# A change to a kernel

A Trainium2 kernel in raw Bass. Each change is traced through the code before it is run; then its result is given, and at the end why.

## The inputs

From the reference program:

~~~python
kernel_name = 'mk_adj_preln_d2_adj_r2_aa3cb6'
~~~

The reference program's inputs, by name, type and shape:

~~~text
x: float32 [128, 128, 128]
adj: float32 [128, 128]
L0_gnn_W1: float32 [128, 128]
L0_gnn_b1: float32 [128]
L0_gnn_W2: float32 [128, 128]
L0_gnn_b2: float32 [128]
L1_gnn_Wg0: float32 [128, 128]
L1_gnn_bg0: float32 [128]
L1_gnn_Wg1: float32 [128, 128]
L1_gnn_bg1: float32 [128]
L1_gnn_Wih: float32 [4, 512, 128]
L1_gnn_Whh: float32 [4, 512, 128]
L1_gnn_bih: float32 [4, 512]
L1_gnn_bhh: float32 [4, 512]
~~~

## The kernel

This version passes the check below. Parts that the changes do not touch are left out, as marked.

~~~python
from contextlib import ExitStack
import concourse.bass as bass
from concourse import mybir
F32 = mybir.dt.float32
ALU = mybir.AluOpType
ACT = mybir.ActivationFunctionType
AX_X = mybir.AxisListType.X
N = 128
F = 16
LEAF = 16
LEVELS = 4
SPLITS = [[64], [32, 96], [16, 48, 80, 112]]
LANES = 2 * LEVELS
QR_SWEEPS = 16
DEFLATE = 8.0 * 2.0 ** -24
QR_EPS2 = (2.0 ** -24) ** 2
TINY = 1e-30
REGULAR = 1e-12
REFINES = 3
BATCH, D = 128, 128
GB = 4
STREAMS = 4
ROUNDS = BATCH // (GB * STREAMS)
GW = GB * D
SKIPS = 4
LN_EPS = 1e-5
GATE_I, GATE_F, GATE_G, GATE_O = range(4)
TWIST = N // 2
HALF = GW // 2
GROUPS = BATCH // GB
RING = 8
FIRST = ROUNDS // 2 * STREAMS * GB
CELLS = [(1, 0, 0, N // 2), (1, 0, N // 2, N // 2)] + [(p, j, 0, N // p) for p in range(2, SKIPS + 1) for j in range(p)]
class Tally:
    def __init__(self, sem, base=0):
        self.sem, self.base, self.n = sem, base, 0
    def did(self, ins):
        ins.then_inc(self.sem, 1)
        self.n += 1
        return self.n
    def last(self, eng):
        eng.wait_ge(self.sem, self.base + self.n)
def build(nc, t_in, out):
    with ExitStack() as ctx:
        def sb(name, shape, dt=F32):
            return ctx.enter_context(nc.sbuf_tensor(name, shape, dt))
        def sem(name):
            return ctx.enter_context(nc.semaphore(name))
        banks = [ctx.enter_context(nc.psum_tensor(f"bank{i}", [128, 512], F32)) for i in range(8)]
# ... lines 50 to 57 left out
        A = sb("A", [N, N])
        uB = sb("uB", [N, 2, N])
        UC = sb("UC", [N, N, 3])
        Um = UC[:, :, 2]
        wB = sb("wB", [N, N])
        sc = sb("sc", [N, 64])
        h_neg = sb("h_neg", [N, 1])
        hB = sb("hB", [N, N])
        eB = sb("eB", [N, N])
        dB = sb("dB", [N, N])
        m = [sb(f"m{i}", [N, N]) for i in range(10)]
        PV = sb("PV", [N, 8 * GW])
        RC = sb("RC", [N, N * LANES])
        BIG = sb("BIG", [N, 8 * GW])
        leaf = sb("leaf", [N, 8 * LEAF + 64])
        half = sb("half", [N, 1])
        leaf3 = sb("leaf3", [N, 17 * LEAF])
        leaf2 = sb("leaf2", [N, 7 * LEAF])
        U = sb("U", [N, N])
        UT = sb("UT", [N, N])
        QT = sb("QT", [N, N])
        cnt = sb("cnt", [N, F])
        XG = sb("XG", [N, F])
        r32 = sb("r32", [N, F])
        r32b = sb("r32b", [N, F])
        D4 = sb("D4", [N, LEVELS, N])
        EV = sb("EV", [N, LEVELS, N])
        wrow = sb("wrow", [N, 6, N])
        V4 = sb("V4", [N, LEVELS, N])
        lam4 = sb("lam4", [N, LEVELS])
        X = sb("X", [N, BATCH, D])
        stats = sb("stats", [N, BATCH, 6])
        ln = sb("ln", [N, 4, BATCH])
        wT = sb("wT", [N, 2, SKIPS, 4 * D])
        adjT = sb("adjT", [N, N])
        bias_nat = sb("bias_nat", [4 * SKIPS, 2, D])
        ahead = sb("ahead", [N, STREAMS * GW])
        act_scratch = sb("act_scratch", [N, 1])
        bias = sb("bias", [N, 4 * SKIPS])
        W1, W2, Wg0, Wg1 = sb("W1", [N, D]), sb("W2", [N, D]), sb("Wg0", [N, D]), sb("Wg1", [N, D])
        b1 = sb("b1", [N, 1])
        b2B, bg0B, bg1B = sb("b2B", [N, D]), sb("bg0B", [N, D]), sb("bg1B", [N, D])
        G0 = sb("G0", [N, N])
        spare = sb("spare", [N, 16 * GW])
        w_nat = spare[:, 0:2 * SKIPS * 4 * D].rearrange("n (c p g h) -> n c p g h", c=2, p=SKIPS, g=4)
        X_CHUNKS = 4
# ... lines 104 to 116 left out
        def per_stream(name):
            return [sem(f"{name}{i}") for i in range(STREAMS)]
# ... lines 119 to 125 left out
        PARTS = sum(2 for _, j, _, _ in CELLS if j)
        MIX, LIN, ZED, CONV, CELL = range(5)
        TURN = CELL + len(CELLS)
        ORDER = [(LIN, i) for i in range(STREAMS)]             + [(n, i) for slot in range(ZED, TURN + 1) for pair, n in (((0, 1), slot), ((2, 3), slot - 1))
               for i in pair if n > LIN] + [(TURN + 1, i) for i in range(STREAMS)] + [(TURN, i) for i in (2, 3)]
        NORM_AT = [c for c, (p, j, _, _) in enumerate(CELLS) if p > 2 and j][:GB]
        adj_in = sem("adj_in")
        consts = sem("consts")
        v_ = sem("v_")
# ... lines 135 to 162 left out
        STEPS = N - 1
        ST, DEN, SGE1, SGE, K3, NHP, PT, R, ACOL = range(10, 19)
        MU = 8
        HUM, HU, HV, HG = range(20, 24)
        def two_sigma(k):
            return sc[:, 24 + k % 2:25 + k % 2]
        def sign(k):
            return sc[:, 26 + k % 2:27 + k % 2]
        def half_x(k):
            return sc[:, 28 + k % 2:29 + k % 2]
        def live(k):
            return slice(k + 1, N)
        def S_(i):
            return sc[:, i:i + 1]
        LP = slice(0, 1)
# ... lines 178 to 186 left out
        det, fresh, length, shrink, lift = (leaf3[LP, 11 * LEAF + c * (LEAF + 1):11 * LEAF + (c + 1) * (LEAF + 1)]
                                            for c in range(5))
# ... lines 189 to 199 left out
        QP = [ahead[:, (6 + c) * N:(7 + c) * N] for c in range(2)]
        QL = [ahead[:, (8 + c) * N:(9 + c) * N] for c in range(2)]
        DOUBLINGS = 6
        diag3 = BIG[:, 5 * GW:5 * GW + 3 * N]
        def squares_done(e):
            return 5 if e == 1 else 2 * e + 2
        def sum_done(e):
            return 2 * e + 5 if e < DOUBLINGS else 2 * DOUBLINGS + 4
        def powers_kept(e):
            return 6 if e == 1 else 3 * e + (2 if e < DOUBLINGS else 1)
        def sum_kept(e):
            return 2 if e == 0 else 3 * e + (6 if e < DOUBLINGS - 1 else 5 if e < DOUBLINGS else 3)
        def batches(v):
            return v.rearrange("p (b t) -> p b t", b=GB)
        def nodes(v):
            return v.rearrange("p (n b) -> p n b", b=GB)
        def window(v, p, j, w0, nw):
            first = w0 * p + j
            return nodes(v)[:, first:first + (nw - 1) * p + 1:p, :]
        bank = [[banks[2 * i + c % 2][:] for c in range(4)] for i in range(STREAMS)]
        def gate(i, q, T):
            return banks[2 * i + (q in (GATE_F, GATE_O))][:, HALF * (q in (GATE_G, GATE_O)):][:, 0:T]
        x_dram = t_in["x"].rearrange("b n d -> n b d")
        out_dram = out.rearrange("b n d -> n b d")
        STAT_LAG = 2
        def stat_at(k):
            return max(0, k - STAT_LAG) + sum(k > 10 * (e + 1) for e in range(BATCH - STEPS + STAT_LAG))
        @block.sync
        def _(sp):
# ... lines 229 to 237 left out
            for t, name in ((b2B, "L0_gnn_b2"), (bg0B, "L1_gnn_bg0"), (bg1B, "L1_gnn_bg1")):
                sp.dma_start(t[:], t_in[name].rearrange("(a d) -> a d", a=1).to_broadcast([N, D])).then_inc(weights_in, 16)
            sp.dma_start(b1[:], t_in["L0_gnn_b1"].rearrange("(d a) -> d a", a=1)).then_inc(weights_in, 16)
            for c, name in enumerate(("L1_gnn_bih", "L1_gnn_bhh")):
# ... lines 242 to 253 left out
        def _(pool):
# ... lines 255 to 272 left out
            S = lambda i, n=1: sg[:, i:i + n]
            PAR, NEG1, HALF, P_, OG = 0, 2, 4, 14, 18
            q = Tally(pool_q)
            def op(ins):
                q.did(ins)
                q.last(pool)
# ... lines 279 to 282 left out
            TT = nc.gpsimd.tensor_tensor
            TS = nc.gpsimd.tensor_scalar
            def go(ins):
                return q.did(ins)
            SQ, SE = pick[:, 1, 0:1], pick[:, 2, 0:1]
# ... lines 288 to 300 left out
            for k in range(QR_SWEEPS):
# ... lines 302 to 320 left out
                go(TS(S(OG), T0, 0.0, 2.0, ALU.is_ge, ALU.mult))
                pool.wait_ge(pool_q, n_p)
                op(TS(S(P_), S(P_), R_, TINY, ALU.add, ALU.add))
                op(TT(S(P_), S(P_), S(HALF), ALU.pow))
# ... lines 325 to 340 left out
                for i in range(1, LEAF):
# ... lines 342 to 349 left out
                    if i == 5:
                        go(TT(span8[:, 7:LEAF], span4[:, 7:LEAF], span4[:, 3:LEAF - 4], ALU.mult))
                    pool.wait_ge(pool_q, max(n_det, n_tail))
                n_len = go(TT(fresh[:, 1:], det[:, 1:], det[:, 1:], ALU.mult))
                go(TT(prod, det[:, 0:LEAF], det[:, 1:], ALU.mult))
# ... lines 355 to 380 left out
            nc.gpsimd.tensor_tensor(ln[:, 2, FIRST:BATCH], ln[:, 1, FIRST:BATCH],
                                    half[:].to_broadcast([N, BATCH - FIRST]), ALU.pow).then_inc(last_dev, 1)
        @block.scalar
        def _(act):
            act.wait_ge(rs_in, 1)
            nc.scalar.activation(m[5][:], m[4][:], ACT.Sqrt).then_inc(rs_out, 1)
            def x_statistics(b):
                total, lower, at = ln[:, 0, b:b + 1], ln[:, 3, b:b + 1], X[:, b, :]
                if b % (BATCH // X_CHUNKS) == 0:
                    act.wait_ge(x_in[b // (BATCH // X_CHUNKS)], 16)
                nc.scalar.activation(QP[0], at, ACT.Copy, accum_out=total).then_inc(stats_done, 1)
                act.wait_ge(stats_done, 3 * b + 1)
                nc.scalar.activation(lower, total, ACT.Copy, scale=-1.0 / D).then_inc(stats_done, 1)
                act.wait_ge(stats_done, 3 * b + 2)
                nc.scalar.activation(QP[1], at, ACT.Square, bias=lower,
                                     accum_out=ln[:, 1, b:b + 1]).then_inc(stats_done, 1)
            for k in range(STEPS):
# ... lines 398 to 400 left out
                nc.scalar.activation(half_x(k), banks[7][:, 0:1], ACT.Abs, scale=0.5).then_inc(sigma_ready, 1)
                nc.scalar.activation(S_(ST), banks[7][:, 1:2], ACT.Copy, bias=TINY).then_inc(sigma_ready, 1)
                act.wait_ge(a_ready, k + 1)
                nc.scalar.activation(S_(ACOL), A[:, t:t + 1], ACT.Copy, scale=below[:, t:t + 1]).then_inc(acol_ready, 1)
# ... lines 405 to 446 left out
            def turn_norm(g):
                for b in range(GB):
                    at = slice(g * GB + b, g * GB + b + 1)
                    ins = nc.scalar.activation(hs[g % STREAMS][:, b * D:(b + 1) * D], X[:, g * GB + b, :],
                                               ACT.Relu, bias=ln[:, 3, at], scale=ln[:, 2, at])
                ins.then_inc(normed, 1)
            def turn_keep(g):
                act.wait_ge(turned_h, g + 1)
                nc.scalar.activation(hT[g % 2], banks[g % 2][:], ACT.Copy).then_inc(h_kept, 1)
            def first_keep(g):
                act.wait_ge(first_ready, g + 1)
                nc.scalar.activation(X[:, g * GB:(g + 1) * GB, :], batches(banks[4 + g % 2][:]),
                                     ACT.Copy).then_inc(first_kept, 1)
# ... lines 460 to 468 left out
            def batch(it, i, b):
                return it * (STREAMS * GB) + (i * GB + b)
            def normalize(it, i, b, done):
                at = bass.ds(batch(it, i, b), 1)
                ins = nc.scalar.activation(hs[i][:, b * D:(b + 1) * D], X[:, at, :].rearrange("p b d -> p (b d)"),
                                           ACT.Relu, bias=ln[:, 3, at], scale=ln[:, 2, at])
                if b == GB - 1:
                    ins.then_inc(done[i], 1)
# ... lines 477 to 488 left out
            def gates(it, c, i, qs):
                p, j, _, nw = CELLS[c]
                T = GB * nw
                for q in qs:
                    if q == GATE_F and j == 0:
                        continue
                    at = (p - 1) * 4 + q
                    last = nc.scalar.activation(gate_out[q][i][:, 0:T], gate(i, q, T),
                                                ACT.Tanh if q == GATE_G else ACT.Sigmoid, bias=bias[:, at:at + 1])
                if q == GATE_F:
                    last.then_inc(acts_ready[i], 1)
            def cell_tanh(it, c, i):
                T = GB * CELLS[c][3]
                act.wait_ge(cell_ready[i], it * len(CELLS) + c + 1)
                nc.scalar.activation(tS[i][:, 0:T], cS[i][:, 0:T], ACT.Tanh).then_inc(tanh_ready[i], 1)
            def second_layer(it, more):
# ... lines 505 to 507 left out
                for n, i in ORDER:
# ... lines 509 to 512 left out
                    elif CELL <= n < TURN:
                        act.wait_ge(gates_ready[i], it * len(CELLS) + c + 1)
                        gates(it, c, i, (GATE_I, GATE_G, GATE_F))
                    if waiting:
# ... lines 517 to 530 left out
        B = [b[:, 0:N] for b in banks]
        M = [x[:] for x in m]
        @block.tensor
        def _(pe):
            n = [0]
            def mms(*jobs):
                n[0] += 1
                pe.wait_ge(to_pe, n[0])
                for j in jobs:
                    if len(j) == 2:
                        last = nc.tensor.transpose(j[0], j[1], ident[:, 0:N])
                    else:
                        last = nc.tensor.matmul(j[0], j[1], j[2], start=True, stop=True)
                last.then_inc(from_pe, 1)
# ... lines 545 to 571 left out
            for e in range(1, DOUBLINGS + 2):
                up, low = (QA, Q1) if e == 1 else (QP[(e - 1) % 2], QL[(e - 1) % 2])
                pe.wait_ge(q_act, powers_kept(e - 1) if e > 1 else 3)
                if e < DOUBLINGS:
                    nc.tensor.matmul(B[3], low, up, start=True, stop=True)
# ... lines 577 to 597 left out
            K = 4 * SKIPS
# ... lines 599 to 608 left out
            def turn(g):
                pe.wait_ge(normed, g + 1)
                if g >= 2:
                    pe.wait_ge(h_kept, g - 1)
                for b in range(GB):
                    last = nc.tensor.transpose(banks[g % 2][:, b * D:(b + 1) * D], hs[g % STREAMS][:, b * D:(b + 1) * D],
                                               ident[:, 0:N])
                last.then_inc(turned_h, 1)
            def first_product(g):
                pe.wait_ge(h_kept, g + 1)
                if g >= 2:
                    pe.wait_ge(first_kept, g - 1)
                for b in range(GB):
                    last = nc.tensor.matmul(banks[4 + g % 2][:, b * D:(b + 1) * D], hT[g % 2][:, b * D:(b + 1) * D], W1[:],
                                            start=True, stop=True)
                last.then_inc(first_ready, 1)
# ... lines 625 to 630 left out
            def also(*jobs):
                for j in jobs:
                    last = nc.tensor.matmul(j[0], j[1], j[2], start=True, stop=True)
                last.then_inc(from_pe, 1)
# ... lines 635 to 674 left out
            def mix(it, i, later):
                pe.wait_ge(h1_ready[i], it + 1)
                if later:
                    pe.wait_ge(acts_ready[i], it * len(CELLS))
                for b in range(GB):
                    last = nc.tensor.matmul(bank[i][0][:, b * N:(b + 1) * N], hs[i][:, b * D:(b + 1) * D], adjT[:],
                                            start=True, stop=True)
                last.then_inc(mix_ready[i], 1)
            def turn_back(it, i):
                pe.wait_ge(hidden_ready[i], it * len(CELLS) + len(CELLS))
                for b in range(GB):
                    last = nc.tensor.transpose(bank[i][1][:, b * D:(b + 1) * D], nodes(HS[i])[:, :, b],
                                               ident[:, 0:N])
                last.then_inc(turned_ready[i], 1)
            def lin(it, i):
                pe.wait_ge(mix_kept[i], it + 1)
                nc.tensor.matmul(bank[i][2], Wg0[:], mixS[i], start=True, stop=True).then_inc(lin_ready[i], 1)
            def zed(it, i):
                pe.wait_ge(y_ready[i], it + 1)
                for b in range(GB):
                    last = nc.tensor.matmul(bank[i][3][:, b * D:(b + 1) * D], yS[i][:, b * N:(b + 1) * N], Wg1[:],
                                            start=True, stop=True)
                last.then_inc(z_ready[i], 1)
            def conv(it, i):
                pe.wait_ge(z_kept[i], it + 1)
                for b in range(GB):
                    last = nc.tensor.matmul(bank[i][0][:, b * N:(b + 1) * N], zS[i][:, b * D:(b + 1) * D], adjT[:],
                                            start=True, stop=True)
                last.then_inc(conv_ready[i], 1)
            def cell(it, c, i):
                p, j, w0, nw = CELLS[c]
                T = GB * nw
# ... lines 707 to 710 left out
                elif j == 0:
                    pe.wait_ge(hidden_ready[i], it * len(CELLS) + c)
                else:
                    pe.wait_ge(tanh_ready[i], it * len(CELLS) + c)
                early = [q for q in todo if q in (GATE_I, GATE_F)]
                for q in early:
                    last = nc.tensor.matmul(gate(i, q, T), wT[:, 0, p - 1, q * D:(q + 1) * D], xt,
                                            start=True, stop=(j == 0))
                if j:
                    pe.wait_ge(hidden_ready[i], it * len(CELLS) + c)
                    for q in early:
                        last = nc.tensor.matmul(gate(i, q, T), wT[:, 1, p - 1, q * D:(q + 1) * D],
# ... lines 723 to 752 left out
        def _(dve):
            t = Tally(v_)
            V = nc.vector
            asked, answered = [0], [0]
            def op(ins):
                t.did(ins)
                t.last(dve)
            def ask(ins):
                ins.then_inc(to_pe, 1)
                asked[0] += 1
                answered[0] += 1
                dve.wait_ge(from_pe, answered[0])
            def S(i, n=1):
                return sc[:, i:i + n]
            def total(dst, a, b, alu=ALU.add, junk=None):
                op(V.tensor_tensor_reduce(out=(m[9][:] if junk is None else junk), in0=a, in1=b, scale=1.0, scalar=0.0,
                                          op0=ALU.mult, op1=alu, accum_out=dst))
            I = ident[:, 0:N]
# ... lines 771 to 782 left out
            op(V.tensor_scalar(M[3], M[1], 0.0, None, ALU.is_gt))
            V.tensor_scalar(M[4], M[1], TINY, None, ALU.max).then_inc(rs_in, 1)
            dve.wait_ge(rs_in, 1)
            dve.wait_ge(rs_out, 1)
# ... lines 787 to 803 left out
            def step(ins):
                h.did(ins)
                return h.n
            def householder(k, before):
# ... lines 808 to 829 left out
                n_mu = step(V.tensor_scalar(S(MU, 2), UC[:, k, 0:2], u_t, None, ALU.mult))
                dve.wait_ge(hv, n_h)
                dve.wait_ge(u_ready, k + 1)
                dve.wait_ge(acol_ready, k + 1)
# ... lines 834 to 858 left out
                following = prepare(k + 1) if k + 1 < STEPS else None
                dve.wait_ge(hv, max(n_a, n_wb))
                V.scalar_tensor_tensor(out=A[:, live(k)], in0=wB[:, live(k)], scalar=S(HU), in1=A[:, live(k)],
                                       op0=ALU.mult, op1=ALU.add).then_inc(a_ready, 1)
                return following
            def prepare(k):
                dve.wait_ge(x_ready, k + 1)
                n_sge1 = step(V.tensor_scalar(S(SGE1), ident[:, N:N + 1], 0.0, 0.5, ALU.is_ge, ALU.subtract))
                step(V.tensor_tensor(UC[:, k, 1:2], ident[:, N:N + 1], below[:, k + 1:k + 2], ALU.mult))
                dve.wait_ge(hv, n_sge1)
                return step(V.tensor_tensor(S(SGE), S(SGE1), ident[:, k + 1:k + 2], ALU.mult))
# ... lines 870 to 886 left out
            def go(ins):
                return t.did(ins)
            def tell(ins):
                ins.then_inc(to_pe, 1)
                asked[0] += 1
                answered[0] += 1
                return answered[0]
            def also():
                answered[0] += 1
                return answered[0]
            def hear(answer):
                dve.wait_ge(from_pe, answer)
            def told():
                dve.wait_ge(to_pe, asked[0])
            rows = tell(V.tensor_tensor(M[2], A[:], I, ALU.mult))
            op(V.scalar_tensor_tensor(out=QH, in0=hB[:], scalar=-1.0, in1=below[:, 0:N], op0=ALU.mult, op1=ALU.mult))
            hear(rows)
            n_dB = go(V.tensor_copy(dB[:], B[3]))
            V.tensor_tensor(Q1, B[4], QH, ALU.mult).then_inc(q_in, 1)
            def variance(r):
                st = stats[:].rearrange("p b s -> p s b")[:, :, r]
                mean, var, off = ln[:, 0, r], ln[:, 1, r], ln[:, 3, r]
                op(V.tensor_tensor(mean, st[:, 1, :], st[:, 4, :], ALU.subtract))
                op(V.tensor_tensor(off, mean, mean, ALU.mult))
                op(V.tensor_tensor(var, st[:, 2, :], st[:, 5, :], ALU.add))
                op(V.scalar_tensor_tensor(out=var, in0=off, scalar=D / 4.0, in1=var, op0=ALU.mult, op1=ALU.add))
                op(V.tensor_tensor(mean, st[:, 1, :], st[:, 4, :], ALU.add))
                V.tensor_scalar(var, var, 1.0 / D, LN_EPS, ALU.mult, ALU.add).then_inc(ln_var, 1)
            def inverse(r):
                mean, var, inv, off = (ln[:, c, r] for c in range(4))
                op(V.reciprocal(inv, inv))
                op(V.tensor_tensor(off, inv, inv, ALU.mult))
                op(V.tensor_tensor(off, off, var, ALU.mult))
                op(V.tensor_scalar(off, off, -0.5, 1.5, ALU.mult, ALU.add))
                op(V.tensor_tensor(inv, off, inv, ALU.mult))
                V.scalar_tensor_tensor(out=off, in0=mean, scalar=-0.5, in1=inv, op0=ALU.mult, op1=ALU.mult)\
                    .then_inc(ln_done, 1)
            dve.wait_ge(stats_done, 3 * BATCH)
            V.tensor_scalar(ln[:, 1, :], ln[:, 1, :], 1.0 / D, LN_EPS, ALU.mult, ALU.add).then_inc(ln_var, 1)
            LO, HI, H1, H2, LAM = 18, 19, 33, 34, 35
            n_e = go(V.scalar_tensor_tensor(out=M[0], in0=eB[:], scalar=-1.0, in1=eB[:], op0=ALU.mult, op1=ALU.max))
            n_E = go(V.tensor_copy(EV[:], eB[:].unsqueeze(1).to_broadcast([N, LEVELS, N])))
            dve.wait_ge(v_, n_dB)
            n_D = go(V.tensor_copy(D4[:], dB[:].unsqueeze(1).to_broadcast([N, LEVELS, N])))
            dve.wait_ge(v_, n_e)
            go(V.tensor_copy(M[1][:, 0:1], M[0][:, 0:1]))
            n_1 = go(V.tensor_tensor(M[1][:, 1:N], M[0][:, 1:N], M[0][:, 0:N - 1], ALU.add))
            n_2 = go(V.tensor_tensor(M[2], eB[:], eB[:], ALU.mult))
            dve.wait_ge(v_, n_1)
            n_3 = go(V.tensor_tensor(M[3], dB[:], M[1], ALU.subtract))
            n_4 = go(V.tensor_tensor(M[4], dB[:], M[1], ALU.add))
            dve.wait_ge(v_, n_2)
            go(V.tensor_scalar(M[2], M[2], TINY, -1.0, ALU.max, ALU.mult))
            dve.wait_ge(v_, n_3)
            go(V.tensor_reduce(S(LO), M[3], AX_X, ALU.min))
            dve.wait_ge(v_, n_4)
            n_h = go(V.tensor_reduce(S(HI), M[4], AX_X, ALU.max))
            def pairs(v, l):
                w = N >> l
                return v[:, w - 1:N - 1].rearrange("p (g s) -> p g s", s=w)
            dve.wait_ge(v_, n_E)
            for l in range(1, LEVELS):
                go(V.tensor_tensor(pairs(D4[:, l, :], l)[:, :, 0:2], pairs(D4[:, l, :], l)[:, :, 0:2],
                                   pairs(M[0], l)[:, :, 0:1].to_broadcast([N, 2 ** l - 1, 2]), ALU.subtract))
                go(V.memset(pairs(EV[:, l, :], l)[:, :, 0:1], 0.0))
            dve.wait_ge(v_, n_h)
            n_h = go(V.tensor_scalar(S(H1), S(HI), S(LO), 1.001 / (N * F), ALU.subtract, ALU.mult))
            for l in range(LEVELS - 1):
                w = N >> (l + 1)
                left, right = slice(w - 1, N, 2 * w), slice(w, N, 2 * w)
                go(V.memset(wrow[:, l, left], 1.0))
                n_s = go(V.tensor_scalar(wrow[:, l, right], eB[:, left], 0.0, -2.0, ALU.is_ge, ALU.mult))
                go(V.tensor_scalar(wrow[:, 3 + l, left], M[0][:, left], 2.0 ** 0.5, None, ALU.mult))
                go(V.tensor_scalar(wrow[:, 3 + l, right], M[0][:, left], 2.0 ** 0.5, None, ALU.mult))
                if l == 0:
                    dve.wait_ge(v_, n_h)
                    n_h = go(V.scalar_tensor_tensor(out=S(LO), in0=S(H1), scalar=-0.5, in1=S(LO),
                                                    op0=ALU.mult, op1=ALU.add))
                dve.wait_ge(v_, n_s)
                go(V.tensor_scalar(wrow[:, l, right], wrow[:, l, right], 1.0, None, ALU.add))
            t.last(dve)
            op(V.tensor_scalar(XG[:], grid[:], S(H1), S(LO), ALU.mult, ALU.add))
            dve.wait_ge(ln_var, 1)
            dve.wait_ge(ln_dev, 1)
            off, var, inv, shift = (ln[:, c, :] for c in range(4))
            op(V.reciprocal(inv, inv))
            op(V.tensor_tensor(off, inv, inv, ALU.mult))
            op(V.tensor_tensor(off, off, var, ALU.mult))
            op(V.tensor_scalar(off, off, -0.5, 1.5, ALU.mult, ALU.add))
            op(V.tensor_tensor(inv, off, inv, ALU.mult))
            V.tensor_tensor(shift, shift, inv, ALU.mult).then_inc(ln_done, 1)
            pivots = PV[:, 0:N * F]
            PV3 = pivots.rearrange("p (i f) -> p i f", f=F)
            def sturm(sem):
                op(V.tensor_tensor(PV3, dB[:].unsqueeze(2).to_broadcast([N, N, F]),
                                   XG[:].unsqueeze(1).to_broadcast([N, N, F]), ALU.subtract))
                s = Tally(sem)
                ends = [(r32, range(0, TWIST), 1), (r32b, range(N - 1, TWIST, -1), -1)]
                told = [0, 0]
                for n in range(TWIST):
                    for e, (r, rows, _) in enumerate(ends):
                        if n < len(rows):
                            if n:
                                dve.wait_ge(sem, told[e])
                            told[e] = s.did(V.reciprocal(r[:], PV3[:, rows[n], :]))
                    for e, (r, rows, way) in enumerate(ends):
                        if n < len(rows):
                            i = rows[n]
                            if i + way == TWIST and e == 0:
                                dve.wait_ge(sem, s.n)
                            else:
                                dve.wait_ge(sem, told[e])
                            told[e] = s.did(V.scalar_tensor_tensor(
                                out=PV3[:, i + way, :], in0=r[:], scalar=M[2][:, min(i, i + way):min(i, i + way) + 1],
                                in1=PV3[:, i + way, :], op0=ALU.mult, op1=ALU.add))
                s.last(dve)
                part = [pivots[:, c * N * F // 4:(c + 1) * N * F // 4] for c in range(4)]
                n_p = [go(V.tensor_scalar(part[c], part[c], 0.0, None, ALU.is_lt)) for c in range(2)]
                for c in range(2):
                    dve.wait_ge(v_, n_p[c])
                    n_p[c] = go(V.scalar_tensor_tensor(out=part[c], in0=part[2 + c], scalar=0.0, in1=part[c],
                                                       op0=ALU.is_lt, op1=ALU.add))
                dve.wait_ge(v_, n_p[1])
                op(V.tensor_tensor(part[0], part[0], part[1], ALU.add))
                op(V.tensor_reduce(cnt[:], part[0].rearrange("p (i f) -> p f i", f=F), AX_X, ALU.add))
            sturm(st1)
            below_j = [BIG[:, c * N:(c + 1) * N] for c in range(2)]
            n_b = [go(V.tensor_scalar(below_j[c], iota_f[:], cnt[:, c:c + 1], None, ALU.is_ge)) for c in range(2)]
            for f in range(2, F):
                c = f % 2
                dve.wait_ge(v_, n_b[c])
                ins = V.scalar_tensor_tensor(out=below_j[c], in0=iota_f[:], scalar=cnt[:, f:f + 1], in1=below_j[c],
                                             op0=ALU.is_ge, op1=ALU.add)
                if f < F - 2:
                    n_b[c] = go(ins)
                else:
                    ins.then_inc(stv, 1)
            hear(also())
            op(V.tensor_scalar(S(LAM), banks[6][:, 0:1], 1.0, S(H1), ALU.subtract, ALU.mult))
            op(V.tensor_tensor(S(LAM), S(LAM), S(LO), ALU.add))
            op(V.tensor_scalar(S(H2), S(H1), 1.0 / F, None, ALU.mult))
            op(V.tensor_scalar(XG[:], iota_f[:, 0:F], S(H2), S(LAM), ALU.mult, ALU.add))
            sturm(st2)
            op(V.tensor_scalar(cnt[:], cnt[:], iota_p[:], None, ALU.is_le))
            op(V.tensor_reduce(S(9), cnt[:], AX_X, ALU.add))
            op(V.tensor_scalar(S(9), S(9), 0.5, S(H2), ALU.subtract, ALU.mult))
            op(V.tensor_tensor(S(LAM), S(LAM), S(9), ALU.add))
            op(V.tensor_copy(lam4[:], S(LAM).to_broadcast([N, LEVELS])))
# ... lines 1035 to 1039 left out
            GAM, ONE, DOWN, UP, ZD, ZU = (BIG[:, c * GW:(c + 1) * GW].rearrange("p (l n) -> p l n", l=LEVELS)
                                          for c in range(6))
            TWO = [slice(0, 2), slice(2, 4)]
            LEAST, NORM, INV = 56, 20, 24
            def twisted(sem):
# ... lines 1045 to 1083 left out
                for h in TWO:
                    dve.wait_ge(v_, n_a[h.start])
                    n_a[h.start] = go(V.tensor_reduce(S(LEAST + h.start, 2), ONE[:, h, :], AX_X, ALU.min))
                for h in TWO:
                    n_u[h.start] = go(V.tensor_tensor(UP[:, h, :], EV[:, h, :], fore[1][:, h, :], ALU.mult))
                for l in range(LEVELS):
                    dve.wait_ge(v_, n_a[l // 2 * 2])
                    n_o[l] = go(V.tensor_scalar(ONE[:, l, :], ONE[:, l, :], S(LEAST + l), None, ALU.is_le))
                for l in range(LEVELS):
                    dve.wait_ge(v_, max(n_o[l], n_u[l // 2 * 2]))
                    n_zd[l] = go(V.tensor_tensor_scan(ZD[:, l, :], DOWN[:, l, :], ONE[:, l, :], 0.0, ALU.mult, ALU.add))
                    n_zu[l] = go(V.tensor_tensor_scan(ZU[:, l, ::-1], UP[:, l, ::-1], ONE[:, l, ::-1], 0.0,
# ... lines 1096 to 1112 left out
            CC, ZZ, LINKED, LF, SIGN, LFA, LFB, PARITY, TEST = 44, 47, 37, 50, 54, 55, 40, 36, 38
# ... lines 1114 to 1133 left out
            for r in range(REFINES):
# ... lines 1135 to 1164 left out
                n_l = go(V.tensor_tensor(M[6], B[1], M[7], ALU.mult))
                dve.wait_ge(v_, n_l)
                n_s = go(V.tensor_tensor_reduce(out=M[8], in0=M[6], in1=I, scale=1.0, scalar=0.0,
                                                op0=ALU.mult, op1=ALU.add, accum_out=S(52)))
# ... lines 1169 to 1199 left out
                elif final:
# ... lines 1201 to 1203 left out
                    n_p = go(V.tensor_copy(S(PARITY), banks[7][:, 0:1]))
                    dve.wait_ge(v_, n_p)
                    go(V.scalar_tensor_tensor(out=S(SIGN), in0=S(LFB), scalar=S(PARITY), in1=S(LFA),
                                              op0=ALU.mult, op1=ALU.add))
                    dve.wait_ge(v_, n_a)
                    op(V.scalar_tensor_tensor(out=M[9], in0=banks[0][:, N:2 * N], scalar=S(PARITY), in1=M[9],
                                              op0=ALU.mult, op1=ALU.add))
# ... lines 1211 to 1225 left out
            n_r = go(V.tensor_scalar(M[2], M[2], 0.0, -2.0, ALU.is_gt, ALU.mult))
            dve.wait_ge(v_, n_c)
            n_c = go(V.tensor_scalar(S(53), S(53), 0.0, -2.0, ALU.is_gt, ALU.mult))
            dve.wait_ge(v_, n_r)
            V.scalar_tensor_tensor(out=U[:], in0=M[2], scalar=1.0, in1=M[0], op0=ALU.add, op1=ALU.mult).then_inc(eig_done, 1)
            dve.wait_ge(v_, n_c)
            op(V.tensor_scalar(S(53), S(53), 1.0, None, ALU.add))
            V.tensor_scalar(UT[:], M[1], S(53), None, ALU.mult).then_inc(eig_done, 1)
            dve.wait_ge(eig_done, 2)
            dve.wait_ge(w_kept, 2 * SKIPS + 3)
            def group(it, i):
                return bass.ds(it * (STREAMS * GB) + i * GB, GB)
            def statistics(it, i):
                dve.wait_ge(x1_ready[i], it + 1)
                for b in range(GB):
                    at = it * (STREAMS * GB) + i * GB + b
                    V.bn_stats(stats[:, at, :], X[:, at, :]).then_inc(stats_done, 1)
            for it in range(ROUNDS):
# ... lines 1244 to 1253 left out
                for i in range(STREAMS):
                    dve.wait_ge(out_ready[i], it + 1)
                    V.tensor_tensor(batches(z0S[i]), batches(bank[i][(3 * it + 1) % 2]),
                                    b2B[:].unsqueeze(1).to_broadcast([N, GB, D]), ALU.add).then_inc(out_kept[i], 1)
                if 0 < it < ROUNDS - 2:
                    statistics(it - 1, 2)
# ... lines 1260 to 1266 left out
            def cell(it, c, i):
                p, j, _, nw = CELLS[c]
                T = GB * nw
                dve.wait_ge(acts_ready[i], it * len(CELLS) + c + 1)
                if j == 0:
                    V.tensor_tensor(cS[i][:, 0:T], gI[i][:, 0:T], gG[i][:, 0:T], ALU.mult).then_inc(cell_ready[i], 1)
                    return
                parts = it * PARTS + sum(2 for _, jj, _, _ in CELLS[:c] if jj)
                V.tensor_tensor(gI[i][:, 0:T], gI[i][:, 0:T], gG[i][:, 0:T], ALU.mult).then_inc(cell_part[i], 1)
                V.tensor_tensor(gF[i][:, 0:T], gF[i][:, 0:T], cS[i][:, 0:T], ALU.mult).then_inc(cell_part[i], 1)
                dve.wait_ge(cell_part[i], parts + 2)
                V.tensor_tensor(cS[i][:, 0:T], gI[i][:, 0:T], gF[i][:, 0:T], ALU.add).then_inc(cell_ready[i], 1)
            def hidden(it, c, i):
                p, j, w0, nw = CELLS[c]
                T = GB * nw
                dve.wait_ge(tanh_ready[i], it * len(CELLS) + c + 1)
                if j < p - 1:
                    V.tensor_tensor(hS[i][:, 0:T], gO[i][:, 0:T], tS[i][:, 0:T], ALU.mult).then_inc(hidden_ready[i], 1)
                else:
                    V.tensor_tensor(window(HS[i], p, j, w0, nw), nodes(gO[i][:, 0:T]), nodes(tS[i][:, 0:T]),
                                    ALU.mult).then_inc(hidden_ready[i], 1)
            def keep_mix(it, i):
                dve.wait_ge(mix_ready[i], it + 1)
                V.tensor_copy(mixS[i], bank[i][0]).then_inc(mix_kept[i], 1)
            def residual(it, i):
                dve.wait_ge(turned_ready[i], it + 1)
                V.tensor_tensor(X[:, group(it, i), :], X[:, group(it, i), :], batches(bank[i][1]),
                                ALU.add).then_inc(sum_ready[i], 1)
            def last_statistics(n, i):
                late = {CELL + 3: 3, CELL + 5: 2, CELL + 6: 1}
                if n in late:
                    statistics(ROUNDS - late[n], i)
                elif (n, i) == (CELL + 8, 3):
                    dve.wait_ge(stats_done, 4 * BATCH)
                    variance(slice(FIRST, BATCH))
                elif (n, i) == (CELL + 10, 3):
                    dve.wait_ge(ln_var, 3)
                    dve.wait_ge(last_dev, 1)
                    inverse(slice(FIRST, BATCH))
            def second_layer(it, more, extra=None):
                waiting = None
                for n, i in ORDER:
                    if n == LIN:
                        dve.wait_ge(lin_ready[i], it + 1)
                        V.tensor_tensor(batches(linS[i]), batches(bank[i][2]),
                                        G0[:].unsqueeze(1).to_broadcast([N, GB, N]), ALU.add).then_inc(lin_kept[i], 1)
                    elif n == ZED:
                        dve.wait_ge(z_ready[i], it + 1)
                        V.tensor_tensor(batches(zS[i]), batches(bank[i][3]),
                                        bg1B[:].unsqueeze(1).to_broadcast([N, GB, D]), ALU.add).then_inc(z_kept[i], 1)
                    elif n == CONV:
                        dve.wait_ge(conv_ready[i], it + 1)
                        V.tensor_scalar(nodes(HS[i]).rearrange("p n b -> p b n"), batches(bank[i][0]), 0.0, None,
                                        ALU.max).then_inc(H_ready[i], 1)
                    elif CELL <= n < TURN:
                        cell(it, n - CELL, i)
# ... lines 1323 to 1339 left out
_INS = ['x', 'adj', 'L0_gnn_W1', 'L0_gnn_b1', 'L0_gnn_W2', 'L0_gnn_b2', 'L1_gnn_Wg0', 'L1_gnn_bg0', 'L1_gnn_Wg1',
        'L1_gnn_bg1', 'L1_gnn_Wih', 'L1_gnn_Whh', 'L1_gnn_bih', 'L1_gnn_bhh']
_OUTS = [((BATCH, N, D), 'float32')]
def kernel(**inputs):
# ... lines 1344 to 1349 left out
    for name in _INS:
        a = _np.ascontiguousarray(inputs[name])
        arrays[f"in_{name}"] = a
        args[name] = nc.dram_tensor(f"in_{name}", a.shape, _mybir.dt.from_np(a.dtype), kind="ExternalInput").ap()
    o = nc.dram_tensor("out_0", _OUTS[0][0], F32, kind="ExternalOutput").ap()
# ... lines 1355 to 1358 left out
~~~

## The check

Each version is built for the chip and then run in the instruction-level simulator with its race detector on. The run must end, and the outputs must be finite and agree with the reference within bounds. A version can fail by a data race, a semaphore race, a deadlock, NaN or inf, wrong values, a read of memory that it has not written, or a refusal by the build. The simulator fills memory that was never written with NaN and refuses most reads of bytes that still belong to an earlier tile. The race detector takes semaphore waits and drains, with what follows from them, as order. Queue order serves between TensorE's matmuls and transposes, except in the row-tile case below; on another engine it does not order a compute instruction's write after an earlier compute instruction's read, whatever the distance. It also counts as data races, when nothing orders them, two engines on one PSUM bank and 32-partition quadrant, reads included; two matmuls from different row tiles of one tiling mode into one bank and quadrant; and two Pool instructions in which different Q7 cores both read or both write the same 16 partitions, the cores being counted from each operand's start partition. A wait on an engine's compute instruction covers its earlier compute instructions. Most reads of SBUF or PSUM bytes last written under another tensor's name are refused, padding included.

## Change 1, to the kernel above

~~~diff
--- before.py
+++ after.py
@@ -25,7 +25,6 @@
 SKIPS = 4
 LN_EPS = 1e-5
 GATE_I, GATE_F, GATE_G, GATE_O = range(4)
-TWIST = N // 2
 HALF = GW // 2
 GROUPS = BATCH // GB
 RING = 8
@@ -78,8 +77,6 @@
         QT = sb("QT", [N, N])
         cnt = sb("cnt", [N, F])
         XG = sb("XG", [N, F])
-        r32 = sb("r32", [N, F])
-        r32b = sb("r32b", [N, F])
         D4 = sb("D4", [N, LEVELS, N])
         EV = sb("EV", [N, LEVELS, N])
         wrow = sb("wrow", [N, 6, N])
@@ -923,7 +920,8 @@
                     .then_inc(ln_done, 1)
             dve.wait_ge(stats_done, 3 * BATCH)
             V.tensor_scalar(ln[:, 1, :], ln[:, 1, :], 1.0 / D, LN_EPS, ALU.mult, ALU.add).then_inc(ln_var, 1)
-            LO, HI, H1, H2, LAM = 18, 19, 33, 34, 35
+            LO, HI, H1, H2, LAM, SCALE = 18, 19, 33, 34, 35, 42
+            DS, MS = M[5], M[6]
             n_e = go(V.scalar_tensor_tensor(out=M[0], in0=eB[:], scalar=-1.0, in1=eB[:], op0=ALU.mult, op1=ALU.max))
             n_E = go(V.tensor_copy(EV[:], eB[:].unsqueeze(1).to_broadcast([N, LEVELS, N])))
             dve.wait_ge(v_, n_dB)
@@ -951,6 +949,8 @@
                 go(V.memset(pairs(EV[:, l, :], l)[:, :, 0:1], 0.0))
             dve.wait_ge(v_, n_h)
             n_h = go(V.tensor_scalar(S(H1), S(HI), S(LO), 1.001 / (N * F), ALU.subtract, ALU.mult))
+            dve.wait_ge(v_, n_h)
+            n_sc = go(V.tensor_scalar(S(SCALE), S(H1), N * F / (8 * 1.001), 1e-12, ALU.mult, ALU.max))
             for l in range(LEVELS - 1):
                 w = N >> (l + 1)
                 left, right = slice(w - 1, N, 2 * w), slice(w, N, 2 * w)
@@ -962,6 +962,8 @@
                     dve.wait_ge(v_, n_h)
                     n_h = go(V.scalar_tensor_tensor(out=S(LO), in0=S(H1), scalar=-0.5, in1=S(LO),
                                                     op0=ALU.mult, op1=ALU.add))
+                    dve.wait_ge(v_, n_sc)
+                    go(V.reciprocal(S(SCALE), S(SCALE)))
                 dve.wait_ge(v_, n_s)
                 go(V.tensor_scalar(wrow[:, l, right], wrow[:, l, right], 1.0, None, ALU.add))
             t.last(dve)
@@ -975,40 +977,96 @@
             op(V.tensor_scalar(off, off, -0.5, 1.5, ALU.mult, ALU.add))
             op(V.tensor_tensor(inv, off, inv, ALU.mult))
             V.tensor_tensor(shift, shift, inv, ALU.mult).then_inc(ln_done, 1)
-            pivots = PV[:, 0:N * F]
-            PV3 = pivots.rearrange("p (i f) -> p i f", f=F)
+            go(V.tensor_scalar(DS, dB[:], S(SCALE), None, ALU.mult))
+            op(V.tensor_scalar(MS, M[2], S(SCALE), S(SCALE), ALU.mult, ALU.mult))
+            PAIRS = N // 2
+            step_of = PV[:].rearrange("p (b r c f) -> p b r c f", r=2, c=2, f=F)
+            det = BIG[:, 0:N * F].rearrange("p (b r f) -> p b r f", r=2, f=F)
+            DS2, MS2 = (v.rearrange("p (b r) -> p b r", r=2) for v in (DS, MS))
+            UPPER, LOWER = slice(0, PAIRS // 2), slice(PAIRS // 2, PAIRS)
+            go(V.memset(step_of[:, 0, 1, 1, :], 0.0))
+            go(V.tensor_copy(step_of[:, 1:PAIRS // 2, 1, 1, :],
+                             MS[:, 1:N // 2 - 2:2].unsqueeze(2).to_broadcast([N, PAIRS // 2 - 1, F])))
+            go(V.tensor_copy(step_of[:, LOWER, 1, 1, :],
+                             MS[:, N // 2 + 1:N:2].unsqueeze(2).to_broadcast([N, PAIRS // 2, F])))
+            term = [M[7][:, e * 4 * F:(e + 1) * 4 * F].rearrange("p (r c f) -> p r c f", r=2, c=2) for e in range(2)]
+            size = [M[8][:, e * 2 * F:(e + 1) * 2 * F].rearrange("p (r f) -> p r f", r=2) for e in range(2)]
+            XS = M[8][:, 4 * F:5 * F]
+            ends_meet = M[8][:, 5 * F:7 * F].rearrange("p (r f) -> p r f", r=2)
+            other = M[8][:, 7 * F:8 * F]
+            RESCALED = (10, 21)
             def sturm(sem):
-                op(V.tensor_tensor(PV3, dB[:].unsqueeze(2).to_broadcast([N, N, F]),
-                                   XG[:].unsqueeze(1).to_broadcast([N, N, F]), ALU.subtract))
+                op(V.tensor_scalar(XS, XG[:], S(SCALE), None, ALU.mult))
+                points = XS.unsqueeze(1).to_broadcast([N, PAIRS // 2, F])
+                for half_of, one in ((UPPER, 0), (LOWER, 1)):
+                    go(V.tensor_tensor(det[:, half_of, 0, :], DS2[:, half_of, 1 - one:2 - one].to_broadcast([N, PAIRS // 2, F]),
+                                       points, ALU.subtract))
+                    n_a = go(V.tensor_tensor(step_of[:, half_of, 1, 0, :],
+                                             DS2[:, half_of, one:one + 1].to_broadcast([N, PAIRS // 2, F]),
+                                             points, ALU.subtract))
+                dve.wait_ge(v_, n_a)
+                n_a = go(V.tensor_tensor(step_of[:, :, 0, 0, :], det[:, :, 0, :], step_of[:, :, 1, 0, :], ALU.mult))
+                go(V.tensor_tensor(step_of[:, :, 0, 1, :], det[:, :, 0, :], step_of[:, :, 1, 1, :], ALU.mult))
+                dve.wait_ge(v_, n_a)
+                go(V.tensor_tensor(step_of[:, :, 0, 0, :], step_of[:, :, 0, 0, :],
+                                   MS2[:, :, 0:1].to_broadcast([N, PAIRS, F]), ALU.add))
+                t.last(dve)
                 s = Tally(sem)
-                ends = [(r32, range(0, TWIST), 1), (r32b, range(N - 1, TWIST, -1), -1)]
-                told = [0, 0]
-                for n in range(TWIST):
-                    for e, (r, rows, _) in enumerate(ends):
-                        if n < len(rows):
-                            if n:
-                                dve.wait_ge(sem, told[e])
-                            told[e] = s.did(V.reciprocal(r[:], PV3[:, rows[n], :]))
-                    for e, (r, rows, way) in enumerate(ends):
-                        if n < len(rows):
-                            i = rows[n]
-                            if i + way == TWIST and e == 0:
-                                dve.wait_ge(sem, s.n)
-                            else:
-                                dve.wait_ge(sem, told[e])
-                            told[e] = s.did(V.scalar_tensor_tensor(
-                                out=PV3[:, i + way, :], in0=r[:], scalar=M[2][:, min(i, i + way):min(i, i + way) + 1],
-                                in1=PV3[:, i + way, :], op0=ALU.mult, op1=ALU.add))
+                ends = [range(0, PAIRS // 2), range(PAIRS - 1, PAIRS // 2 - 1, -1)]
+                told = [s.did(V.tensor_copy(det[:, rows[0], :, :], step_of[:, rows[0], :, 0, :])) for rows in ends]
+                for n in range(1, PAIRS // 2):
+                    for e, rows in enumerate(ends):
+                        dve.wait_ge(sem, told[e])
+                        told[e] = s.did(V.tensor_tensor(term[e], step_of[:, rows[n], :, :, :],
+                                                        det[:, rows[n - 1], :, :].unsqueeze(1).to_broadcast([N, 2, 2, F]),
+                                                        ALU.mult))
+                    for e, rows in enumerate(ends):
+                        dve.wait_ge(sem, told[e])
+                        told[e] = s.did(V.tensor_tensor(det[:, rows[n], :, :], term[e][:, :, 0, :], term[e][:, :, 1, :], ALU.add))
+                    if n in RESCALED:
+                        for e, rows in enumerate(ends):
+                            dve.wait_ge(sem, told[e])
+                            now = det[:, rows[n], :, :]
+                            told[e] = s.did(V.scalar_tensor_tensor(out=size[e], in0=now, scalar=-1.0, in1=now,
+                                                                   op0=ALU.mult, op1=ALU.max))
+                        for e in range(2):
+                            dve.wait_ge(sem, told[e])
+                            told[e] = s.did(V.scalar_tensor_tensor(out=size[e][:, 0, :], in0=size[e][:, 0, :], scalar=TINY,
+                                                                   in1=size[e][:, 1, :], op0=ALU.add, op1=ALU.add))
+                        for e in range(2):
+                            dve.wait_ge(sem, told[e])
+                            told[e] = s.did(V.reciprocal(size[e][:, 0, :], size[e][:, 0, :]))
+                        for e, rows in enumerate(ends):
+                            dve.wait_ge(sem, told[e])
+                            now = det[:, rows[n], :, :]
+                            told[e] = s.did(V.tensor_tensor(now, now, size[e][:, 0:1, :].to_broadcast([N, 2, F]), ALU.mult))
                 s.last(dve)
-                part = [pivots[:, c * N * F // 4:(c + 1) * N * F // 4] for c in range(4)]
-                n_p = [go(V.tensor_scalar(part[c], part[c], 0.0, None, ALU.is_lt)) for c in range(2)]
-                for c in range(2):
-                    dve.wait_ge(v_, n_p[c])
-                    n_p[c] = go(V.scalar_tensor_tensor(out=part[c], in0=part[2 + c], scalar=0.0, in1=part[c],
-                                                       op0=ALU.is_lt, op1=ALU.add))
-                dve.wait_ge(v_, n_p[1])
-                op(V.tensor_tensor(part[0], part[0], part[1], ALU.add))
-                op(V.tensor_reduce(cnt[:], part[0].rearrange("p (i f) -> p f i", f=F), AX_X, ALU.add))
+                upper, lower = PAIRS // 2 - 1, PAIRS // 2
+                go(V.tensor_tensor(ends_meet, det[:, upper, :, :], det[:, lower, :, :], ALU.mult))
+                go(V.tensor_tensor(other, det[:, upper, 0, :], det[:, lower, 1, :], ALU.mult))
+                lead, odd, even = (step_of[:, :, 0, 0, :], step_of[:, :, 0, 1, :], step_of[:, :, 1, 0, :])
+                n_l = go(V.tensor_scalar(lead, det[:, :, 0, :], 0.0, None, ALU.is_lt))
+                go(V.tensor_scalar(even[:, 0:PAIRS:PAIRS - 1, :], det[:, 0:PAIRS:PAIRS - 1, 1, :], 0.0, None, ALU.is_lt))
+                dve.wait_ge(v_, n_l)
+                go(V.scalar_tensor_tensor(out=ends_meet[:, 0, :], in0=ends_meet[:, 1, :],
+                                                scalar=MS[:, N // 2 - 1:N // 2], in1=ends_meet[:, 0, :],
+                                                op0=ALU.mult, op1=ALU.add))
+                go(V.tensor_scalar(other, other, 0.0, None, ALU.is_lt))
+                n_c = go(V.scalar_tensor_tensor(out=odd, in0=det[:, :, 1, :], scalar=0.0, in1=lead,
+                                                op0=ALU.is_lt, op1=ALU.not_equal))
+                go(V.scalar_tensor_tensor(out=even[:, 1:lower, :], in0=det[:, 1:lower, 1, :], scalar=0.0,
+                                          in1=lead[:, 0:upper, :], op0=ALU.is_lt, op1=ALU.not_equal))
+                go(V.scalar_tensor_tensor(out=even[:, lower:PAIRS - 1, :], in0=det[:, lower:PAIRS - 1, 1, :], scalar=0.0,
+                                                in1=lead[:, lower + 1:PAIRS, :], op0=ALU.is_lt, op1=ALU.not_equal))
+                dve.wait_ge(v_, n_c)
+                n_c = go(V.scalar_tensor_tensor(out=odd[:, lower, :], in0=ends_meet[:, 0, :], scalar=0.0, in1=other,
+                                                op0=ALU.is_lt, op1=ALU.not_equal))
+                dve.wait_ge(v_, n_c)
+                sums = det[:, :, 0, :]
+                op(V.tensor_tensor(sums, odd, even, ALU.add))
+                for w in (PAIRS // 2, PAIRS // 4):
+                    op(V.tensor_tensor(sums[:, 0:w, :], sums[:, 0:w, :], sums[:, w:2 * w, :], ALU.add))
+                op(V.tensor_reduce(cnt[:], sums[:, 0:PAIRS // 4, :].rearrange("p b f -> p f b"), AX_X, ALU.add))
             sturm(st1)
             below_j = [BIG[:, c * N:(c + 1) * N] for c in range(2)]
             n_b = [go(V.tensor_scalar(below_j[c], iota_f[:], cnt[:, c:c + 1], None, ALU.is_ge)) for c in range(2)]
~~~

### Trace

1. The diff in order.
 - Hunks 1 and 2: `TWIST`, `r32` and `r32b` go.
 - Hunk 3: new column `SCALE` = 42 of `sc`; `DS, MS = M[5], M[6]`.
 - Hunk 4: `n_sc` writes `S(SCALE)` from `S(H1)`.
 - Hunk 5: reciprocal of `S(SCALE)` in place at l == 0.
 - Hunk 6: `step_of` over all 4096 columns of `PV`, `det` over `BIG[:, 0:2048]`, `term` in `M[7]`, and `size`, `XS`, `ends_meet`, `other` in `M[8]`. `sturm` becomes a recursion on determinants, two rows at a time, on the same `st1`/`st2`.

2. Scale factor. H1 is (HI-LO)*1.001/2048, so `n_sc` gives (HI-LO)/8, floored at 1e-12. `dve.wait_ge(v_, n_h)` precedes the read of H1, and `dve.wait_ge(v_, n_sc)` precedes the reciprocal. The LO update writes LO, already read by H1 under the wait on n_h. `t.last(dve)` after the loop covers the reciprocal before `DS` and `MS` read it. Does column 42 meet a live one? LO, HI, H1, H2, LAM are 18, 19, 33 to 35; PARITY 36 and LFB 40 come later. No printed overlap.

3. Shapes. 64 pairs * 2 * 2 * 16 = 4096 = 8*GW. `det` is 64*2*16 = 2048. `term[1]` ends at column 128 of `M[7]`. `size` takes 0:64 of `M[8]`, `XS` 64:80, `ends_meet` 80:112, `other` 112:128. Nothing overlaps and nothing leaves its tensor. `diag3` starts at `BIG` column 2560, above `det`.

4. Coupling slices. `MS[:, 1:62:2]` is 1, 3, ..., 61: 31 values for pairs 1..31; pair b needs the coupling of rows 2b-1 and 2b, so b = 1 gets 1 and b = 31 gets 61. `MS[:, 65:128:2]` is 65..127: 32 values for pairs 32..63; pair 32 needs rows 65/66, index 65. Pair 63 takes MS[127], computed from the whole of `eB`, and its column c = 1 is never used by the start copy. Pair 0 gets the memset. All of `step_of[.., 1, 1, :]` is therefore written.

5. Step matrices. For upper pairs `det[.., 0]` temporarily holds d(2b+1)-x and `step[1,0]` holds d(2b)-x; for lower ones the two swap. Then step[0,0] = product + MS[2b] and step[0,1] = (second diagonal term)*coupling. Expanding D(2b+1) = (d-x)D(2b) + MS[2b]*D(2b-1) gives exactly these entries. `MS` is negative e squared times SCALE squared, matching the sign of the old update.

6. Is the preparation ordered? `op` on XS waits for every earlier `v_` increment, including memset and copies. The four subtractions write disjoint ranges. The wait on the last `n_a` covers all four. The in-place add waits for its own product; the step[0,1] product between them writes elsewhere. `t.last(dve)` then closes everything before the chain.

7. Chain by hand. Copies give told = [1, 2]. n = 1: wait 1, `term[0]` from pair 1 and det[0], count 3; wait 2, `term[1]` from pairs 62 and 63, count 4. Sums wait 3 and 4, counts 5 and 6. n = 2: wait 5 before `term[0]` is overwritten; the sum that read it is number 5, so write-after-read is ordered. n = 10 adds 8 instructions, each waiting on the preceding stage of its own end; the scaling in place waits for the reciprocal. At n = 21 `size` is rewritten after waits far past its n = 10 readers. n = 31 reaches pairs 31 and 32. Total 2 + 31*4 + 16 = 142, then `s.last`. The broadcast operand has three free dims, 2, 2 and 16, within the three-dimensional patterns that the Trainium skill (DVE scalar operands page) gives for tensor_tensor.

8. Can a product overflow? On an interval of length 8 each row multiplies by at most about 8, so 22 rows before the first rescale give 2^66. After n = 21, ten pairs remain: 2^60 per end, and `ends_meet` reaches at most about 2^120, below 2^128. Can it underflow? A bulk much narrower than the interval, say coupling 0.3 and falling toward the bottom rows, gives about 1e-24 over 22 rows, above the `TINY` = 1e-30 that is added; the reciprocal stays finite. The meeting product of 40 rows stays well above 1e-38 for such data, though the inputs are not printed.

9. Count. `odd` compares det1 with lead in the same pair; `even` covers pairs 0 and 63 directly, 1..31 against lead 0..30, 32..62 against lead 33..63. That is 128 row signs. Row 64 is `odd[lower]`, replaced by the sign of full determinant over `other`; full = lead*lead + MS[63]*det1*det1, which is right. Away from the meeting of the two ends, an exact zero still yields one sign change, since MS is negative.

10. Order in the count. The wait on `n_l` covers `ends_meet`, `other` and `lead`, each issued at or before it. `n_c` for `odd` is issued after the in-place updates of `ends_meet[0]` and `other`, so its wait covers both. The second `n_c` follows both `even` slices. Then `sums` overwrites `det` row 0, whose readers are all below that count. Folds 32 and 16 leave 16 blocks, and the reduce takes 16.

11. Second call. `step[1,1]` is never written by `lead`, `odd` or `even`, so it survives. `below_j` occupies `BIG` 0:256: its DVE writes follow the `op` reduce, and TensorE reads it before `hear(also())`; `det` is rewritten only afterwards. The TensorE jobs on it are left out; the `from_pe` wait is the printed fence.

12. Other engines. The power doubling runs beside `sturm` on `QP`, `QL` (in `ahead`), `QA` and `Q1`, the last made from `QH`; the definitions of `QA`, `Q1` and `QH` are left out. Could they lie in `M[5..8]`, `PV` 2048: or `BIG` 0:2048? No printed line puts them there. ScalarE's early write of `m[5]` is fenced by `rs_out`. The name `det` also belongs to Pool's view of `leaf3`, but the new one is local to the DVE function and Pool keeps its own.

13. Forecast: the printed lines show sound arithmetic and closed hazards. The riskiest new access is the wider use of `PV`, `BIG` and `M[5..8]` next to other engines; for the reused `BIG` part `hear(also())` closes it, the rest depends on unprinted placements. A secondary risk is range in the determinants, held by `RESCALED`. A pass is expected.

Verdict before the run: it passes the check (chance of passing: 80 in 100).

### Result

The version passed the check. It also gave the right result on a Trainium2 chip.

## Why change 1 passed

A near version failed with a data race:

~~~text
RaceCondition: Single-core race (core 0)
READ(sc) without proper synchronization with prior op WRITE(sc) which is DVE instruction #2600, but this READ is only synchronized with DVE instructions through #2599.
Prior Instruction I-14233 : DVE TensorScalarPtr wait:S[v_]>=47 out=[dt.float32@sc_set+42:[[64, 128], [1, 1]]] in=[dt.float32@sc_set+33:[[64, 128], [1, 1]], 255.74425574425578, 0.000000000001] op0=AluOpType.mult reverse0=False op1=AluOpType.max reverse1=False apply_transpose=False is_tensor_scalar_addr=False is_scalar_tensor_tensor=False is_tensor_tensor_scan=False negate_second_output=False  update:S[v_]++1
[cut]
~~~

From that version to this one (the hunks that bear on the fault; one other is left out):

~~~diff
--- before.py
+++ after.py
@@ -951,5 +951,5 @@
             n_h = go(V.tensor_scalar(S(H1), S(HI), S(LO), 1.001 / (N * F), ALU.subtract, ALU.mult))
             dve.wait_ge(v_, n_h)
-            go(V.tensor_scalar(S(SCALE), S(H1), N * F / (8 * 1.001), 1e-12, ALU.mult, ALU.max))
+            n_sc = go(V.tensor_scalar(S(SCALE), S(H1), N * F / (8 * 1.001), 1e-12, ALU.mult, ALU.max))
             for l in range(LEVELS - 1):
                 w = N >> (l + 1)
@@ -963,4 +963,5 @@
                     n_h = go(V.scalar_tensor_tensor(out=S(LO), in0=S(H1), scalar=-0.5, in1=S(LO),
                                                     op0=ALU.mult, op1=ALU.add))
+                    dve.wait_ge(v_, n_sc)
                     go(V.reciprocal(S(SCALE), S(SCALE)))
                 dve.wait_ge(v_, n_s)
~~~

The easiest place to break is `SCALE`. It is written from `H1`, then inverted in place on the same engine. The version has `dve.wait_ge(v_, n_sc)` directly before `go(V.reciprocal(S(SCALE), S(SCALE)))`.

The near version lacks that wait. Its last wait there is on `n_h`, the `H1` instruction issued just before the `SCALE` write. The message fits: the write at `sc_set+42`, with constants 255.744 (2048/8.008) and 1e-12, is DVE #2600, and the read is synchronized only through #2599. The reader is cut; it is likely the reciprocal, since the `LO` update before it reads only columns 33 and 18.

The deciding rule is the check's: only waits and drains order a read after a write. The Trainium skill's Vector engine page agrees that the DRAIN does not make a same-engine read-after-write safe. It also reports that one intervening DVE op removed the staleness, and several stand here, so harm on a chip is unclear (not run).

This version's wait on `n_l` makes `ends_meet`, `other` and `lead` complete before `ends_meet[:, 0, :]` and `other` are updated in place and `lead` is read. No run shown tests the lack of that wait; the near version's message is about `sc`.

The trace in hindsight. The forecast was right. Step 2 decided it by quoting `dve.wait_ge(v_, n_sc)` before the reciprocal; step 10 closed the second place through `n_l`. Recounted and holding: 142 increments, 31 and 32 couplings, 128 row signs, columns up to 128 of `M[8]`, 16 blocks left. The estimate in step 8, "about 1e-24 over 22 rows", does not follow from a coupling of 0.3 alone: 0.3^22 is about 3e-12, and the assumed fall is unquantified, so it was a guess about unprinted inputs. Step 12 rested on left-out definitions of `QA`, `Q1` and `QH`. The pass settles both doubts for the tested inputs. Step 13 ranked buffer placement as the riskiest, whereas the near version broke at `SCALE`.

To carry over. When a new value is produced and then updated in place on the Vector engine, check that a wait names the count of that very producer or of a later compute instruction of that engine, that an explicit drain stands between, or that the order follows from such waits through another engine, since a wait on the instruction issued just before it leaves the value unordered.
